# A change to a kernel

A Trainium2 kernel in Tile. Each change is traced through the code before it is run; then its result is given, and at the end why.

## The inputs

The reference program's inputs, by name, type and shape:

~~~text
L0_attn_u: float32 [2, 1024, 1024]
L0_attn_Lambda_ri: float32 [64, 2]
L0_attn_p_ri: float32 [64, 2]
L0_attn_q_ri: float32 [64, 2]
L0_attn_Vc_ri: float32 [64, 64, 2]
L0_attn_Ct_ri: float32 [1, 64, 2]
L0_attn_Bp: float32 [64, 1]
L0_attn_D: float32 [1]
L0_attn_log_step: float32 [1]
L0_ffn_gate_qweight: int32 [128, 2752]
L0_ffn_gate_scales: float32 [8, 2752]
L0_ffn_gate_qzeros: int32 [8, 344]
L0_ffn_gate_g_idx: int32 [1024]
L0_ffn_up_qweight: int32 [128, 2752]
L0_ffn_up_scales: float32 [8, 2752]
L0_ffn_up_qzeros: int32 [8, 344]
L0_ffn_up_g_idx: int32 [1024]
L0_ffn_down_qweight: int32 [344, 1024]
L0_ffn_down_scales: float32 [21, 1024]
L0_ffn_down_qzeros: int32 [21, 128]
L0_ffn_down_g_idx: int32 [2752]
~~~

## The kernel

This version passes the check below. Parts that the changes do not touch are left out, as marked.

~~~python
import math
from contextlib import ExitStack
import concourse.bass as bass
import concourse.tile as tile
from concourse import mybir
from concourse.masks import make_identity
from concourse._compat import with_exitstack
F32 = mybir.dt.float32
BF16 = mybir.dt.bfloat16
I32 = mybir.dt.int32
U8 = mybir.dt.uint8
F32R = mybir.dt.float32r
AF = mybir.ActivationFunctionType
ALU = mybir.AluOpType
AX = mybir.AxisListType
PSUM = bass.MemoryType.PSUM
DRAM = bass.MemoryType.DRAM
P = 128
HID = 1024
INTER = 2752
TOK = 2048
TB = 512
NT = TB // P
NC = HID // P
NF = (INTER + P - 1) // P
GK = 8
GD = 21
TW = 6
WIDE = INTER // P
HALF = INTER - WIDE * P
WAVES = [list(range(3 * w, 3 * w + 3)) for w in range(5)] + [[15, 16], [17, 18], [19, 20]]
STEPS = [(w, g) for w in range(len(WAVES)) for g in range(GK)]
NH = HID // 512
NST = 64
EPS = 1e-5
# ... lines 36 to 38 left out
ROUND = 12582912.0
def width(f):
    return min(P, INTER - f * P)
@with_exitstack
def macaron_s4_kernel(
# ... lines 44 to 60 left out
    up_qz,
    up_idx,
    down_qw,
    down_s,
    down_qz,
    down_idx,
    c_rows,
    c_half,
    c_dft,
    c_eight,
    c_shift,
    c_row,
    out,
):
    nc = tc.nc
    u = u.flatten_outer_dims()
    out = out.flatten_outer_dims()
    const = ctx.enter_context(tc.tile_pool(name="const", bufs=1))
    small = ctx.enter_context(tc.tile_pool(name="small", bufs=2))
    xpool = ctx.enter_context(tc.tile_pool(name="x", bufs=10))
    xtpool = ctx.enter_context(tc.tile_pool(name="xT", bufs=2))
    hpool = ctx.enter_context(tc.tile_pool(name="h", bufs=2 * NF))
    wpool = ctx.enter_context(tc.tile_pool(name="w", bufs=6))
    gpool = ctx.enter_context(tc.tile_pool(name="g", bufs=2))
    ypool = ctx.enter_context(tc.tile_pool(name="y", bufs=4))
    apool = ctx.enter_context(tc.tile_pool(name="acc", bufs=6, space=PSUM))
    ppool = ctx.enter_context(tc.tile_pool(name="ps", bufs=2, space=PSUM))
    dpool = ctx.enter_context(tc.tile_pool(name="dram", bufs=1, space=DRAM))
    def bank(name):
        return ppool.tile([P, 512], F32, tag="ps", name=name)
    def acc(name):
        return apool.tile([P, 512], F32, tag="acc", name=name)
    def t4(name):
        return xpool.tile([P, HID], F32, tag="x", name=name)
    def t2(name, dt=F32):
        return hpool.tile([P, 512], dt, tag="h", name=name)
    ident = const.tile([P, P], F32, tag="ident", name="ident")
    make_identity(nc, ident)
    row_t = const.tile([P, 1], F32, tag="row", name="row_t")
    shift_t = const.tile([P, 1], I32, tag="shift", name="shift_t")
    x = {}
    ln = {}
    def load_x(b, src):
        x[b] = []
        for t in range(NT):
            xt = t4(f"x_{b}_{t}")
            nc.sync.dma_start(xt, src[t])
            x[b].append(xt)
    def rows_of(dram, b):
        return [dram[bass.ds(b * TB + t * P, P), :] for t in range(NT)]
    def moments(b, k, then=None):
        name = f"{b}_{k}"
        stats = small.tile([P, NT, 2, 6], F32, tag="stats", name=f"stats_{name}")
        mv = small.tile([P, NT, 2], F32, tag="mv", name=f"mv_{name}")
        for t in range(NT):
            for i in range(2):
                nc.vector.bn_stats(stats[:, t, i, :], x[b][t][:, bass.ts(i, 512)])
            nc.vector.bn_aggr(mv[:, t, :], stats[:, t, :, :].rearrange("p a s -> p (a s)"))
            if then:
                then(t, mv[:, t, 0:1])
        ve = small.tile([P, NT], F32, tag="ve", name=f"ve_{name}")
        nc.vector.tensor_scalar(ve, mv[:, :, 1], EPS, None, ALU.add)
        r = small.tile([P, NT], F32, tag="r", name=f"r_{name}")
        half = small.tile([P, NT], I32, tag="half", name=f"half_{name}")
        nc.vector.tensor_scalar(half, ve.bitcast(I32), 1, None, ALU.logical_shift_right)
        nc.vector.tensor_scalar(
            r.bitcast(I32), half, -1.0, float(0x5F3759DF), ALU.mult, ALU.add
        )
        ln[b] = (mv, ve, r)
    def deviations(b, k, sign=1.0):
        mv, ve, r = ln.pop(b)
        e = small.tile([P, NT], F32, tag="e", name=f"e_{b}_{k}")
        for three in (3.0, 12.0, 768.0):
            nc.vector.tensor_tensor(e, r, r, ALU.mult)
            nc.vector.tensor_tensor(e, e, ve, ALU.mult)
            nc.vector.scalar_tensor_tensor(r, e, three, r, ALU.subtract, ALU.mult)
        nc.vector.tensor_scalar(r, r, -sign / 8192, None, ALU.mult)
        for t in range(NT):
            ln[b, t] = (mv[:, t, 0:1], r[:, t : t + 1], k)
    def normalized(b, t):
        m, r, k = ln[b, t]
        n = t4(f"xn_{b}_{k}_{t}")
        nc.vector.tensor_scalar(n, x[b][t], m, r, ALU.subtract, ALU.mult)
        return n
    def turned(n, half, name, bank=bank):
        ps = bank(name)
        for k in range(4):
            nc.tensor.transpose(ps[:, bass.ts(k, P)], n[:, bass.ts(4 * half + k, P)], ident)
        return ps.rearrange("p (c t) -> p c t", c=4)
    pieces = {}
    def turn(b, t, n, half, bank=bank):
        k = ln[b, t][2]
        if b not in pieces:
            pieces[b] = [
                xtpool.tile([P, NC, TB], F32R, tag="xT", name=f"xT{w}_{b}_{k}") for w in ("h", "l")
            ]
        hi, lo = (a[:, 4 * half : 4 * half + 4, bass.ts(t, P)] for a in pieces[b])
        ps = turned(n, half, f"pt_{b}_{k}_{t}_{half}", bank)
        nc.scalar.copy(hi, ps)
        nc.vector.tensor_tensor(lo, ps, hi.bitcast(F32), ALU.subtract)
    def warm():
        ps = bank("warm")
        for _ in range(32):
            nc.tensor.transpose(ps[:, :P], ident, ident)
    UNITS = 2 * WIDE + 1
    rat = const.tile([P, UNITS, GK], F32, tag="rat", name="rat")
    ratd = const.tile([P, NC, GD], F32, tag="ratd", name="ratd")
    s_gu = const.tile([P, UNITS, GK], F32, tag="s_gu", name="s_gu")
    s_dn = const.tile([P, NC, GD], F32, tag="s_dn", name="s_dn")
    z_dram = dpool.tile([2 * GK, INTER], BF16, tag="z", name="z_dram")
    zd_dram = dpool.tile([GD, HID], BF16, tag="zd", name="zd_dram")
    ok = const.tile([P, 8], F32, tag="ok", name="ok")
    flag = const.tile([1, 1], I32, tag="flag", name="flag")
    SEG = 8
    SEGD = 4
    def zero_points():
        n, nd = INTER // 8 // SEG, HID // 8 // SEGD
        z = t2("zq").bitcast(I32)[:, : n + nd]
        nc.gpsimd.memset(z, 0)
        for i, src in enumerate((gate_qz, up_qz)):
            own = slice(GK * SEG * i, GK * SEG * (i + 1))
            nc.scalar.dma_start(z[own, :n], src.rearrange("g (s n) -> (g s) n", s=SEG))
        nc.scalar.dma_start(z[: GD * SEGD, n:], down_qz.rearrange("g (s n) -> (g s) n", s=SEGD))
        zi = t4("zi").bitcast(I32)[:, : 8 * (n + nd)]
        for k in range(8):
            nc.vector.tensor_scalar(
# ... lines 187 to 191 left out
                ALU.bitwise_and,
            )
        tab = t2("ztab").bitcast(BF16)[:, : 8 * (n + nd)]
        nc.vector.tensor_scalar(tab, zi, 1.0, None, ALU.add)
        nc.scalar.dma_start(z_dram.rearrange("g (s n) -> (g s) n", s=SEG), tab[:, : 8 * n])
        nc.scalar.dma_start(
            zd_dram.rearrange("g (s n) -> (g s) n", s=SEGD), tab[: GD * SEGD, 8 * n :]
        )
    def inverse(inv, s, name):
        sq = t2(f"sq_{name}")[:, : s.shape[1]]
        nc.vector.tensor_tensor(sq, s, s, ALU.mult)
        nc.vector.scalar_tensor_tensor(inv, sq, 2.0**-60, s, ALU.is_lt, ALU.add)
        nc.vector.reciprocal(inv, inv)
    def scales(k0, k1, queue=nc.sync):
        n = k1 - k0
        row = t4(f"srow_{k0}")
        for m, src in enumerate((gate_s, up_s)):
            queue.dma_start(row[m * GK : (m + 1) * GK, : n * P], src[:, k0 * P : k1 * P])
        ps = bank(f"ps_s{k0}")
        u0, u1 = 2 * k0, 2 * k1
        for k in range(n):
            nc.tensor.transpose(
                ps[:, bass.ts(k, 2 * GK)], row[: 2 * GK, bass.ts(k, P)], ident[: 2 * GK, : 2 * GK]
            )
        if k1 == WIDE:
            row = t2("srow_half")
            for m, src in enumerate((gate_s, up_s)):
                queue.dma_start(row[:GK, m * HALF : (m + 1) * HALF], src[:, WIDE * P :])
            nc.tensor.transpose(ps[:, bass.ts(2 * n, GK)], row[:GK, :P], ident[:GK, :GK])
            u1 = UNITS
        s = s_gu[:, u0:u1]
        flat = lambda a: a.rearrange("p u g -> p (u g)")
        nc.vector.tensor_copy(flat(s), ps[:, : (u1 - u0) * GK])
        inv = t2(f"inv_{k0}")[:, : (u1 - u0) * GK]
        inverse(inv, flat(s), k0)
        own = rat[:, u0:u1]
        inv = inv.rearrange("p (u g) -> p u g", g=GK)
        nc.vector.tensor_tensor(own[:, :, : GK - 1], s[:, :, : GK - 1], inv[:, :, 1:], ALU.mult)
        nc.vector.tensor_copy(own[:, :, GK - 1 :], s[:, :, GK - 1 :])
    def scales_down():
        ps = bank("ps_d")
        for i in range(2):
            row = t2(f"drow_{i}")
            nc.sync.dma_start(row[:GD], down_s[:, bass.ts(i, 512)])
            for k in range(4):
                nc.tensor.transpose(
                    ps[:, bass.ts(4 * i + k, GD)], row[:GD, bass.ts(k, P)], ident[:GD, :GD]
                )
        n = NC * GD
        flat = s_dn.rearrange("p c g -> p (c g)")
        nc.vector.tensor_copy(flat, ps[:, :n])
        inv = t2("inv_d")[:, :n]
        inverse(inv, flat, "d")
        inv = inv.rearrange("p (c g) -> p c g", c=NC)
# ... lines 246 to 249 left out
    def in_range(s, col):
        n = s.shape[1]
        sq = t2(f"rs_{col}")[:, :n]
        nc.vector.tensor_tensor(sq, s, s, ALU.mult)
        for k, (op, lim) in enumerate(((ALU.is_ge, 2.0**-60), (ALU.is_le, 2.0**60))):
            t = t2(f"rg_{col}_{k}")[:, :n]
            nc.vector.tensor_scalar(t, sq, lim, None, op)
            nc.vector.tensor_reduce(ok[:, col + k : col + k + 1], t, AX.X, ALU.min)
    def in_order():
        nc.gpsimd.memset(ok, 1.0)
        in_range(s_gu.rearrange("p u g -> p (u g)"), 0)
        in_range(s_dn.rearrange("p c g -> p (c g)"), 2)
        ix = t4("ix")
        for dst, src, o in ((row_t, c_row, HID - 2), (shift_t.bitcast(F32), c_shift.bitcast(F32), HID - 1)):
            nc.sync.dma_start(ix[:, o : o + 1], src)
# ... lines 265 to 271 left out
        nc.sync.dma_start(raw[full : full + 1, 2, : INTER - full * P], down_idx[full * P :].unsqueeze(0))
        f = t4("ixf")[:32, : 3 * P].rearrange("p (i k) -> p i k", i=3)
        nc.vector.tensor_copy(f, raw)
        nc.vector.tensor_scalar(f, f, float(GD - 1), None, ALU.min)
        want = small.tile([32, 1], F32, tag="want", name="want")
# ... lines 277 to 282 left out
        all_ok = small.tile([P, 1], F32, tag="all_ok", name="all_ok")
        nc.vector.tensor_reduce(all_ok, ok[:, 0:6], AX.X, ALU.min)
        ps = bank("ps_ok")
        nc.tensor.matmul(ps[:1, :1], all_ok, ok[:, 6:7], start=True, stop=True)
        nc.vector.tensor_scalar(flag, ps[:1, :1], P - 0.5, None, ALU.is_lt)
    def units(w):
        got = [2 * f + i for i in range(2) for f in WAVES[w]]
        return got + [2 * WIDE] * (w == len(WAVES) - 1)
    width_of = lambda w: len(units(w)) * P
    w_q = [
        dpool.tile([HID, width_of(w)], F32, tag=f"wq{w}", name=f"wq{w}") for w in range(len(WAVES))
    ]
    wd_q = [dpool.tile([INTER, 512], F32, tag=f"wdq{a}", name=f"wdq{a}") for a in range(NH)]
    def columns(w):
        f0, f1 = WAVES[w][0], WAVES[w][-1] + 1
        got = [(i, f0 * P, f1 * P) for i in range(2)]
        if w == len(WAVES) - 1:
            got += [(i, WIDE * P, INTER) for i in range(2)]
        o = 0
        for i, lo, hi in got:
            yield slice(o, o + hi - lo), i, lo, hi
            o += hi - lo
    packed = {}
    NIBBLES = 0x0F0F0F0F
    def fetch(w):
        raw = t4(f"raw_{w}").bitcast(I32)[:, : width_of(w)]
        for own, i, lo, hi in columns(w):
            nc.sync.dma_start(raw[:, own], (gate_qw, up_qw)[i][:, lo:hi])
        packed[w] = [raw, None]
    def fetch_zeros(w):
        z = t4(f"z_{w}").bitcast(BF16)[:, : width_of(w)]
        for own, i, lo, hi in columns(w):
            src = z_dram[GK * i : GK * i + GK, lo:hi]
            nc.sync.dma_start(z[:, own], src.unsqueeze(1).to_broadcast([GK, 16, hi - lo]))
        packed[w][1] = z
    def bytes_of(raw, even):
        nc.vector.tensor_scalar(even, raw, NIBBLES, None, ALU.bitwise_and)
        nc.vector.tensor_scalar(raw, raw, 4, NIBBLES, ALU.logical_shift_right, ALU.bitwise_and)
        view = lambda a: a.bitcast(U8).rearrange("p (n k) -> p k n", k=4)
        return view(even), view(raw)
    def split(w):
        raw = packed[w][0]
        even = t4(f"even_{w}").bitcast(I32)[:, : width_of(w)]
        packed[w][0] = bytes_of(raw, even)
    def dequantize(w, j):
        parts, z = packed[w]
        q = wpool.tile([P, width_of(w)], F32R, tag="w", name=f"q_{w}_{j}")
        src = parts[j % 2][:, j // 2, :]
        nc.vector.tensor_tensor(q, src, z, ALU.subtract)
        dst = w_q[w].rearrange("(r j) n -> j r n", j=8)[j]
        nc.sync.dma_start(dst, q.bitcast(F32))
        if j == 7:
            packed.pop(w)
    def fetch_down(a, rt):
        n = min(P, INTER // 8 - rt * P)
        cs = bass.ts(a, 512)
        both = t4(f"rawd_{a}_{rt}").bitcast(I32)[:n].rearrange("p (i n) -> p i n", i=2)
        nc.sync.dma_start(both[:, 0], down_qw[rt * P : rt * P + n, cs])
        z = t4(f"zd_{a}_{rt}").bitcast(BF16)[:n, :512]
        g0 = 8 * rt
        full = min(8, GD - g0)
        src = zd_dram[g0 : g0 + full, cs]
        nc.sync.dma_start(z[: 16 * full], src.unsqueeze(1).to_broadcast([full, 16, 512]))
        if n > 16 * full:
            rest = n - 16 * full
            nc.sync.dma_start(z[16 * full :], zd_dram[GD - 1 : GD, cs].to_broadcast([rest, 512]))
        packed[a, rt] = (both, z)
    def split_down(a, rt):
        both, z = packed[a, rt]
        packed[a, rt] = (bytes_of(both[:, 0], both[:, 1]), z)
    def dequantize_down(a, rt, j):
        parts, z = packed[a, rt]
        n = z.shape[0]
        q = wpool.tile([P, 512], F32R, tag="w", name=f"qd_{a}_{rt}_{j}")[:n]
        nc.vector.tensor_tensor(q, parts[j % 2][:, j // 2, :], z, ALU.subtract)
        rows = wd_q[a][8 * P * rt : 8 * P * rt + 8 * n]
        nc.sync.dma_start(rows.rearrange("(r j) n -> j r n", j=8)[j], q.bitcast(F32))
        if j == 7:
            packed.pop((a, rt))
    def first_weights(up, dn, at):
        for w in range(1, len(WAVES)):
            s0 = 8 * w - 12
            at(up, max(0, s0 - 3), lambda w=w: (fetch(w), fetch_zeros(w)))
            at(up, max(0, s0 - 1), lambda w=w: split(w))
            for j in range(8):
                s = s0 + j if w > 1 else j // 2
                at(up, s, lambda w=w, j=j: dequantize(w, j))
        s0 = len(STEPS) - 12
        when = lambda n: (up, s0 + n) if n < 12 else (dn, (5 * (n - 12)) // 6)
        for n in range(6 * 8):
            k, j = divmod(n, 8)
            a, rt = divmod(k, 3)
            if j == 0:
                at(*when(max(0, n - 3)), lambda a=a, rt=rt: fetch_down(a, rt))
                at(*when(max(0, n - 1)), lambda a=a, rt=rt: split_down(a, rt))
            at(*when(n), lambda a=a, rt=rt, j=j: dequantize_down(a, rt, j))
    AHEAD = 3
    def load_w(j, s):
        w, g = STEPS[s]
        t = wpool.tile([P, width_of(w)], F32R, tag="w", name=f"w_{j}_{s}")
        nc.sync.dma_start(t.bitcast(F32), w_q[w][bass.ts(g, P), :])
        return t
    def load_down(j, a, f):
        t = wpool.tile([P, 512], F32R, tag="w", name=f"wd_{j}_{a}_{f}")
        m = width(f)
        for o in range(0, P, m):
            nc.sync.dma_start(t[o : o + m].bitcast(F32), wd_q[a][f * P : f * P + m, :])
        return t
    h = {}
    def scaled(on_act, dst, src, sc):
        if on_act:
            nc.scalar.activation(dst, src, AF.Copy, scale=sc)
        else:
            nc.vector.tensor_tensor(dst, src, sc.to_broadcast([P, TB]), ALU.mult)
    def gate_up(j, b, hooks):
        hi, lo = pieces.pop(b)
        ps = {}
        ready = {s: load_w(j, s) for s in range(AHEAD)}
        for s, (wi, g) in enumerate(STEPS):
            if s + AHEAD < len(STEPS):
                ready[s + AHEAD] = load_w(j, s + AHEAD)
            for hook in hooks.get(s, ()):
                hook()
            w = ready.pop(s)
            fs = WAVES[wi]
            n = len(fs)
            order = [(2 * f + i, i * n + u) for u, f in enumerate(fs) for i in range(2)]
            if wi == len(WAVES) - 1:
                order.append((2 * WIDE, 2 * n))
            for pos, (unit, col) in enumerate(order):
                if g == 0:
                    ps[unit] = acc(f"pg_{j}_{unit}")
                p = ps[unit]
                for k, part in enumerate((lo, hi)):
                    nc.tensor.matmul(
                        p,
                        w[:, bass.ts(col, P)],
                        part[:, g, :],
                        start=(g == 0 and k == 0),
                        stop=(g == GK - 1 and k == 1),
                        skip_group_check=True,
                    )
                if g < GK - 1:
                    on_act = unit % 2 == 0 or (j == 0 and pos == 1)
                    if unit == 2 * WIDE:
                        on_act = g % 2 == 0
                    scaled(on_act, p, p, rat[:, unit, g : g + 1])
                elif unit == 2 * WIDE:
                    gated_half(j, ps.pop(unit))
                elif unit % 2:
                    gated(j, unit // 2, ps.pop(unit - 1), ps.pop(unit))
    def gated(j, f, pg, pu):
        g = gpool.tile([P, TB], F32, tag="g", name=f"g_{j}_{f}")
        nc.scalar.activation(g, pg, AF.Silu, scale=rat[:, 2 * f, GK - 1 :])
        hf = gpool.tile([P, TB], F32, tag="hf", name=f"hf_{j}_{f}")
        last = rat[:, 2 * f + 1, GK - 1 :]
        nc.vector.scalar_tensor_tensor(hf, pu, last, g, ALU.mult, ALU.mult)
        hi = hpool.tile([P, TB], F32R, tag="h", name=f"hh_{j}_{f}")
        nc.gpsimd.tensor_copy(hi, hf)
        lo = hpool.tile([P, TB], F32R, tag="h", name=f"hl_{j}_{f}")
        nc.gpsimd.tensor_tensor(lo, hf, hi.bitcast(F32), ALU.subtract)
        h[f] = (hi, lo)
    def gated_half(j, p):
        last = rat[:, 2 * WIDE, GK - 1 :]
        low, high = slice(0, HALF), slice(HALF, P)
        g = gpool.tile([P, TB], F32, tag="g", name=f"g_{j}_half")
        nc.scalar.activation(g[high], p[low], AF.Silu, scale=last[low])
        hf = gpool.tile([P, TB], F32, tag="hf", name=f"hf_{j}_half")
        nc.vector.scalar_tensor_tensor(hf[high], p[high], last[high], g[high], ALU.mult, ALU.mult)
        both = hpool.tile([P, TB], F32R, tag="h", name=f"hb_{j}")
        nc.vector.tensor_copy(both[high], hf[high])
        nc.vector.tensor_tensor(both[low], hf[high], both[high].bitcast(F32), ALU.subtract)
        h[WIDE] = (both,)
    yT = {}
    def down(j, b, hooks):
        steps = [(a, f) for a in range(NH) for f in range(NF)]
        ready = {d: load_down(j, *steps[d]) for d in range(AHEAD)}
        for d, (a, f) in enumerate(steps):
            if d + AHEAD < len(steps):
                ready[d + AHEAD] = load_down(j, *steps[d + AHEAD])
            for hook in hooks.get(d, ()):
                hook()
            w = ready.pop(d)
            if f == 0:
                ps = [acc(f"po_{j}_{a}_{c}") for c in range(4)]
            for c in range(4):
                for k, part in enumerate(reversed(h[f])):
                    nc.tensor.matmul(
                        ps[c],
                        w[:, bass.ts(c, P)],
                        part,
                        start=(f == 0 and k == 0),
                        stop=(f == NF - 1),
                        skip_group_check=True,
                    )
                on_act = c % 2 == 0 or (j == 0 and c == 1 and f % 4 < 3)
                if f < GD - 1:
                    scaled(on_act, ps[c], ps[c], ratd[:, 4 * a + c, f : f + 1])
                elif f == NF - 1:
                    y = ypool.tile([P, TB], F32, tag="y", name=f"y_{j}_{a}_{c}")
                    scaled(on_act, y, ps[c], ratd[:, 4 * a + c, GD - 1 :])
                    yT[a, c] = y
        h.clear()
    def back(b, a, t):
        ps = bank(f"pb_{b}_{a}_{t}")
        for c in range(4):
            nc.tensor.transpose(ps[:, bass.ts(c, P)], yT[a, c][:, bass.ts(t, P)], ident)
        part = x[b][t][:, bass.ts(a, 512)]
        nc.vector.tensor_tensor(part, part, ps, ALU.add)
    toeplitz = const.tile([P, HID], F32, tag="toeplitz", name="toeplitz")
    k_dram = dpool.tile([1, P - 1 + HID], F32, tag="k", name="k_dram")
    s4 = {}
    def s4_poles():
        vc = t4("s4_vc").rearrange("p (c m) -> p c m", c=8)
        free = vc[:, 4:8, :].rearrange("p c m -> p (c m)")
        used = [0]
        def tiny(n=1, dt=F32):
            used[0] += n
            return free[:, used[0] - n : used[0]].bitcast(dt)
        vec = tiny(8).rearrange("p (v c) -> p v c", c=2)
        vcr = vc[:, 0:2, :].rearrange("p c m -> p (c m)")[:, : 2 * NST]
# ... lines 504 to 510 left out
        nc.sync.dma_start(ls, log_step.partition_broadcast(P))
        rows = [t4("s4_sin"), t4("s4_cos")]
        for i in range(2):
            nc.sync.dma_start(rows[i], c_rows[i].partition_broadcast(P))
# ... lines 515 to 533 left out
        nc.vector.tensor_scalar(neg, vec[:, 0, :], -1.0, None, ALU.mult)
        dr = t4("s4_dr")
        nc.scalar.activation(dr, cs, AF.Copy, scale=neg[:, 0:1])
        di = sn
        nc.scalar.activation(di, sn, AF.Copy, scale=alpha)
        yield
        nc.vector.scalar_tensor_tensor(di, cs, neg[:, 1:2], di, ALU.mult, ALU.add)
# ... lines 541 to 543 left out
        yield
        sq = t4("s4_sq")
        nc.vector.tensor_tensor(sq, di, di, ALU.mult)
        yield
# ... lines 548 to 584 left out
    def s4_roots():
        ps = bank("s4_sums")
        for c in range(NC):
            nc.tensor.matmul(
                ps[:, 8 * c : 8 * c + 8],
                s4["poles"][:, bass.ts(c, P)],
# ... lines 591 to 593 left out
            )
        work = t4("s4_work")
        used = [0]
        def tiny(n):
            used[0] += n
            return work[:, used[0] - n : used[0]]
        sums = tiny(8 * NC).rearrange("p (c k) -> p c k", k=8)
        nc.vector.tensor_copy(sums.rearrange("p c k -> p (c k)"), ps[:, : 8 * NC])
# ... lines 602 to 610 left out
        def op(o, l, r, f):
            if o not in tmp:
                tmp[o] = tiny(NC)
            nc.vector.tensor_tensor(tmp[o], l, r, f)
            return tmp[o]
        mul, add, sub = ALU.mult, ALU.add, ALU.subtract
        yield
# ... lines 618 to 645 left out
    def s4_response():
        tables = [t4("s4_tc"), t4("s4_ts")]
        for i in range(2):
            nc.sync.dma_start(tables[i], c_dft[:, i, :])
        ps = bank("s4_k")
        for r in range(8):
            for i in range(2):
                nc.tensor.matmul(
                    ps[:, r : r + 1],
                    tables[i].rearrange("p (a r) -> p r a", r=8)[:, r, :],
# ... lines 656 to 658 left out
                )
        k = t4("s4_response")
        d, none = k[:1, 8:9], k[:1, P : 2 * P - 1]
        nc.sync.dma_start(d, dskip.unsqueeze(0))
# ... lines 663 to 668 left out
    def s4_toeplitz():
        both = [t4("s4_rows"), t4("s4_turn")]
        rows, turn = both[0], both[1][:, :P]
        nc.gpsimd.memset(turn, 0.0)
        nc.gpsimd.affine_select(
            out=turn,
            in_=turn,
            pattern=[[1, P]],
            compare_op=ALU.not_equal,
# ... lines 678 to 680 left out
        )
        first = k_dram[:]
        nc.sync.dma_start(rows, bass.AP(first.tensor, first.offset, [[1, P], [1, HID]]))
        for i in range(NH):
            ps = bank(f"s4_t{i}")
# ... lines 686 to 691 left out
    def s4_tables():
        yield from s4_poles()
        yield
        yield from s4_roots()
        yield
        s4_response()
        yield
        s4_toeplitz()
    def convolve(b, t, lhsT, name):
        for nh in range(2):
# ... lines 702 to 704 left out
            for c in range(last + 1):
                lo = max(P * c, 512 * nh)
                nc.tensor.matmul(
# ... lines 708 to 710 left out
                    start=(c == 0),
                    stop=(c == last),
                )
            part = x[b][t][:, bass.ts(nh, 512)]
            nc.vector.tensor_tensor(part, part, ps, ALU.add)
    def turn_whole(n, name):
        s = t4(name).rearrange("p (c t) -> p c t", c=NC)
        for half in range(2):
            ps = turned(n, half, f"{name}_{half}")
            dst = s[:, 4 * half : 4 * half + 4, :]
            if half:
                nc.vector.tensor_copy(dst, ps)
            else:
                nc.scalar.copy(dst, ps)
        return s
    def general():
        w_f = [
            dpool.tile([P, 2, NC, width(f)], F32, tag=f"wf{f}", name=f"wf{f}") for f in range(NF)
        ]
        wd_f = [dpool.tile([width(f), HID], F32, tag=f"wdf{f}", name=f"wdf{f}") for f in range(NF)]
        def one_hot(dst, idx_dram, n, groups, packed, name):
            raw = t4(f"ix_{name}")
            i = raw[:, :n].bitcast(I32)
            nc.sync.dma_start(i, idx_dram.partition_broadcast(P))
            f = t4(f"if_{name}")[:, :n]
            nc.vector.tensor_copy(f, i)
            neg = raw[:, :n]
# ... lines 738 to 744 left out
        def gather_table(dst, s_dram, z_dram, groups, n, name):
            s = t4(f"s_{name}")[:, :n]
            nc.gpsimd.memset(s, 0.0)
            for k in range(3):
                nc.sync.dma_start(s[32 * k : 32 * k + groups, :], s_dram)
            z = small.tile([P, P], I32, tag="z", name=f"z_{name}")[96:P, : n // 8]
# ... lines 751 to 759 left out
            for k in range(1, 3):
                for lo in range(k, 3):
                    rows = slice(32 * lo, 32 * lo + 32)
                    nc.vector.tensor_tensor(s[rows, :], s[rows, :], dst[rows, :], ALU.subtract)
                    nc.vector.tensor_copy(dst[rows, :], s[rows, :])
        def table(s_dram, z_dram, groups, n, name):
            tab = t2(f"tab_{name}").bitcast(BF16)
            gather_table(tab[:, :n], s_dram, z_dram, groups, n, name)
            return tab
        def weights(part, lhsT_of, rhs_of, n, parts, name):
            view = lambda ps: ps[: part.shape[0], : n * parts]
            for what, rows, op in (("z", slice(96, P), ALU.subtract), ("s", slice(0, 96), ALU.mult)):
                ps = bank(f"p{what}_{name}")
                for k in range(parts):
                    lhsT = lhsT_of(k)[rows]
                    nc.tensor.matmul(
                        ps[: lhsT.shape[1], k * n : (k + 1) * n],
                        lhsT,
# ... lines 778 to 780 left out
                    )
                src = part.bitcast(I32) if what == "z" else part
                nc.vector.tensor_tensor(part, src, view(ps), op)
        oh = []
        for i, ix in enumerate((gate_idx, up_idx)):
            o = t2(f"oh_{i}").bitcast(BF16)
            one_hot(o, ix, HID, GK, True, f"{i}")
            oh.append(o)
        for f in range(NF):
# ... lines 790 to 798 left out
            for i, src in enumerate((gate_qw, up_qw)):
                qw = t2(f"qw_{f}_{i}").bitcast(I32)[:, :m]
                nc.sync.dma_start(qw, src[:, f * P : f * P + m])
                for a in range(2):
                    w = t2(f"w1_{f}_{i}_{a}")[:, : 4 * m]
                    for j in range(4):
                        nc.vector.tensor_scalar(
# ... lines 806 to 825 left out
        for c0 in range(0, INTER, HID):
            n = min(HID, INTER - c0)
            o = t2(f"ohd_{c0}").bitcast(BF16)
            one_hot(o[:, :n], down_idx[c0 : c0 + n], n, GD, False, f"d{c0}")
            ohd.append(o)
        for f in range(NF):
            m = width(f)
            wd = t4(f"wd1_{f}")
            wi = wd.bitcast(I32)[:m]
            for k in range(8):
# ... lines 836 to 849 left out
        def packed_rows(n, t, xt, name):
            for half in range(2):
                ps = bank(f"{name}_{t}_{half}")
                for k in range(4):
                    src = n.rearrange("p (r j) -> p j r", j=NC)[:, 4 * half + k, :]
                    nc.tensor.transpose(ps[:, bass.ts(k, P)], src, ident)
                for k in range(4):
                    nc.vector.tensor_copy(xt[4 * half + k][:, bass.ts(t, P)], ps[:, bass.ts(k, P)])
        def feed_forward(b, k):
            moments(b, k)
            deviations(b, k)
            xt = [t2(f"xt_{b}_{k}_{c}") for c in range(NC)]
            for t in range(NT):
                packed_rows(normalized(b, t), t, xt, f"pp_{b}_{k}")
            hs = []
            for f in range(NF):
                m = width(f)
                got = []
                for i in range(2):
                    ps = acc(f"pf_{b}_{k}_{f}_{i}")
                    for a in range(2):
                        w = t2(f"wl_{b}_{k}_{f}_{i}_{a}").rearrange("p (j n) -> p j n", j=4)
                        w = w[:, :, :m]
                        nc.sync.dma_start(w, w_f[f][:, i, 4 * a : 4 * a + 4, :])
                        for j in range(4):
                            c = 4 * a + j
                            nc.tensor.matmul(
                                ps[:m], w[:, j, :], xt[c], start=(c == 0), stop=(c == NC - 1)
                            )
                    got.append(ps)
                g = gpool.tile([P, TB], F32, tag="g", name=f"gf_{b}_{k}_{f}")
                nc.scalar.activation(g[:m], got[0][:m], AF.Silu)
                hf = t2(f"hf_{b}_{k}_{f}")
                nc.vector.tensor_tensor(hf[:m], g[:m], got[1][:m], ALU.mult)
                hs.append(hf)
            for t0 in range(0, NT, 2):
                ps = {(t, nh): acc(f"pd_{b}_{k}_{t}_{nh}") for t in (t0, t0 + 1) for nh in range(2)}
                for f in range(NF):
                    m = width(f)
                    wd = t4(f"wdl_{b}_{k}_{t0}_{f}")
                    nc.sync.dma_start(wd[:m], wd_f[f])
                    for (t, nh), p in ps.items():
                        nc.tensor.matmul(
                            p,
                            hs[f][:m, bass.ts(t, P)],
# ... lines 895 to 901 left out
        for _ in s4_tables():
            pass
        for b in range(TOK // TB):
# ... lines 905 to 907 left out
            deviations(b, 2)
            for t in range(NT):
                s = turn_whole(normalized(b, t), f"gt_{b}_{t}")
                convolve(b, t, lambda c: s[:, c, :], f"g{b}_{t}")
            feed_forward(b, 3)
            for t, dst in enumerate(rows_of(out, b)):
                nc.sync.dma_start(dst, x[b][t])
            x.pop(b)
    x_dram = [dpool.tile([P, HID], F32, tag=f"xs{t}", name=f"xs{t}") for t in range(TOK // P)]
    saved = lambda b: x_dram[b * NT : (b + 1) * NT]
    JOBS = [(0, 1), (1, 1), (0, 3), (1, 3), (2, 1), (3, 1), (2, 3), (3, 3)]
    def fast():
        for j, (b, k) in enumerate(JOBS):
            prev = JOBS[j - 1] if j else None
            after = JOBS[j + 1] if j + 1 < len(JOBS) else None
            up, dn = {}, {}
            def at(hooks, s, f):
                hooks.setdefault(s, []).append(f)
            if prev:
                pb, pk = prev
                for t in range(NT):
                    at(up, t, lambda t=t: back(pb, 1, t))
                if pk == 1:
                    late = 30 if j == 1 else 0
                    at(up, 4, lambda: moments(pb, 2))
                    at(up, 5, lambda: deviations(pb, 2))
                    s4x, s4n = {}, {}
                    def norm(t):
                        s4n[t] = normalized(pb, t)
                    def swap(t):
                        s4x[t] = turn_whole(s4n.pop(t), f"st_{pb}_{t}")
                    def conv(t):
                        s = s4x.pop(t)
                        convolve(pb, t, lambda c: s[:, c, :], f"{pb}_{t}")
                    for t in range(NT):
                        at(up, late + 8 + 4 * t, lambda t=t: norm(t))
                        at(up, late + 10 + 4 * t, lambda t=t: swap(t))
                        at(up, late + 12 + 4 * t, lambda t=t: conv(t))
                    at(up, late + 27, lambda: moments(pb, 3))
                    at(up, late + 28, lambda: deviations(pb, 3))
                    def save():
                        for t, dst in enumerate(saved(pb)):
                            nc.sync.dma_start(dst, x[pb][t])
                    at(up, late + 28, save)
                else:
                    def store():
                        for t, dst in enumerate(rows_of(out, pb)):
                            nc.sync.dma_start(dst, x[pb][t])
                        x.pop(pb)
                    at(up, 4, store)
            if j == 0:
                for s, k0, k1 in ((2, 3, 11), (12, 11, 19), (20, 19, WIDE)):
                    at(up, s, lambda k0=k0, k1=k1: scales(k0, k1))
                at(up, 28, scales_down)
                first_weights(up, dn, at)
            if j == 1:
                tables = s4_tables()
                for s in range(2, 42):
                    at(up, s, lambda: next(tables, None))
            if j == 2:
                at(up, 30, in_order)
            if after:
                ab, ak = after
                if ak == 1:
                    at(up, 55 if j == 0 else 6, lambda: load_x(ab, rows_of(u, ab)))
                    stage, o = (dn, 0) if j == 0 else (up, 44)
                    at(stage, o, lambda: moments(ab, 1))
                    at(stage, o + 1, lambda: deviations(ab, 1))
                an = {}
                def anorm(t):
                    an[t] = normalized(ab, t)
                o = 3 if j == 0 else 0
                for t in range(NT):
                    at(dn, o + 1 + 4 * t, lambda t=t: anorm(t))
                    at(dn, o + 2 + 4 * t, lambda t=t: turn(ab, t, an[t], 0))
                    at(dn, o + 4 + 4 * t, lambda t=t: turn(ab, t, an[t], 1))
            at(dn, 21, lambda: load_x(b, rows_of(u, b) if k == 1 else saved(b)))
            for t in range(NT):
                at(dn, NF + 5 + 4 * t, lambda t=t: back(b, 0, t))
            gate_up(j, b, up)
            down(j, b, dn)
        b = JOBS[-1][0]
        for t, dst in enumerate(rows_of(out, b)):
            back(b, 1, t)
            nc.sync.dma_start(dst, x[b][t])
    zero_points()
    x[0] = [t4(f"x_0_{t}") for t in range(NT)]
    for t, src in enumerate(rows_of(u, 0)):
        nc.sync.dma_start(x[0][t], src)
        if t == 1:
            fetch(0)
    warm()
    scales(0, 3, nc.scalar)
    split(0)
    fetch_zeros(0)
    first = []
    def less_mean(t, m):
        n = t4(f"xn_0_1_{t}")
        nc.scalar.activation(n, x[0][t], AF.Identity, bias=m, scale=-1.0)
        first.append(n)
    moments(0, 1, less_mean)
    deviations(0, 1, -1.0)
    for i in range(8):
        dequantize(0, i)
    for t in range(NT):
        nc.scalar.activation(first[t], first[t], AF.Copy, scale=ln[0, t][1])
        turn(0, t, first[t], 0, acc)
    for t in range(NT):
        turn(0, t, first[t], 1)
    x.pop(0)
    fast()
    x.clear()
    other = nc.values_load(flag)
    with tc.If(other > 0):
        general()
_INS = [
    "L0_attn_u",
    "L0_attn_Lambda_ri",
    "L0_attn_p_ri",
    "L0_attn_q_ri",
    "L0_attn_Vc_ri",
    "L0_attn_Ct_ri",
    "L0_attn_Bp",
    "L0_attn_D",
# ... lines 1032 to 1045 left out
_OUTS = [((2, 1024, 1024), "float32")]
def _constants():
    import numpy as _np
    L = HID
# ... lines 1050 to 1052 left out
    half = _np.stack([_np.cos(a), _np.sin(a)]).reshape(2, NC, P).transpose(2, 0, 1)
    turn = 2 * _np.pi * ((_np.arange(P)[:, None] * k[None, :]) % L) / L
    dft = _np.stack([_np.cos(turn), _np.sin(turn)], axis=1)
    e = _np.arange(8)
    r = (e[:, None, None] - e[None, :, None]) * e[None, None, :]
# ... lines 1058 to 1060 left out
    f = lambda v: _np.ascontiguousarray(v, dtype=_np.float32)
    return {
        "c_rows": f(rows),
        "c_half": f(half),
# ... lines 1065 to 1069 left out
def kernel(**inputs):
    import numpy as _np
    import concourse.bacc as _bacc
    import concourse.tile as _tile
    from concourse import mybir as _mybir
    from concourse.bass_utils import run_bass_kernel_spmd as _run
    nc = _bacc.Bacc("TRN2", target_bir_lowering=False, num_devices=1)
# ... lines 1077 to 1079 left out
    for name, a in given.items():
        arrays[f"in_{name}_dram"] = a
        args.append(
            nc.dram_tensor(
# ... lines 1084 to 1086 left out
    for i, (shape, dtype) in enumerate(_OUTS):
        dt = _mybir.dt.from_np(_np.dtype(dtype))
        args.append(nc.dram_tensor(f"out_{i}_dram", shape, dt, kind="ExternalOutput").ap())
# ... lines 1090 to 1092 left out
    got = tuple(r.results[0][f"out_{i}_dram"] for i in range(len(_OUTS)))
    return got[0]
~~~

## The check

Each version is built for the chip and then run in the instruction-level simulator with its race detector on. The run must end, and the outputs must be finite and agree with the reference within bounds. A version can fail by a data race, a semaphore race, a deadlock, NaN or inf, wrong values, a read of memory that it has not written, or a refusal by the build. The simulator fills memory that was never written with NaN and refuses most reads of bytes that still belong to an earlier tile. Tile gives a tile its slot at its first write; tiles of one tag take their slots in the order in which the code first writes them, while other ready work may be reordered; a deadlock over slots is found when the kernel is built.

## Change 1, to the kernel above

~~~diff
--- before.py
+++ after.py
@@ -73,6 +73,20 @@
     out,
 ):
     nc = tc.nc
+    def in_written_order(*engines):
+        last = {}
+        for ins in list(nc.cur_bb.bb.instructions):
+            if ins.engine in engines:
+                if ins.engine in last:
+                    tc.add_manual_dep(
+                        ins,
+                        last[ins.engine],
+                        mybir.DependencyInfo(
+                            mybir.DependencyClass.NoSync, mybir.DependencyReason.DATA
+                        ),
+                        reason="written order",
+                    )
+                last[ins.engine] = ins.name
     u = u.flatten_outer_dims()
     out = out.flatten_outer_dims()
     const = ctx.enter_context(tc.tile_pool(name="const", bufs=1))
@@ -158,10 +172,6 @@
         ps = turned(n, half, f"pt_{b}_{k}_{t}_{half}", bank)
         nc.scalar.copy(hi, ps)
         nc.vector.tensor_tensor(lo, ps, hi.bitcast(F32), ALU.subtract)
-    def warm():
-        ps = bank("warm")
-        for _ in range(32):
-            nc.tensor.transpose(ps[:, :P], ident, ident)
     UNITS = 2 * WIDE + 1
     rat = const.tile([P, UNITS, GK], F32, tag="rat", name="rat")
     ratd = const.tile([P, NC, GD], F32, tag="ratd", name="ratd")
@@ -204,7 +214,7 @@
         nc.vector.reciprocal(inv, inv)
     def scales(k0, k1, queue=nc.sync):
         n = k1 - k0
-        row = t4(f"srow_{k0}")
+        row = t4(f"srow_{k0}") if n > 4 else t2(f"srow_{k0}")
         for m, src in enumerate((gate_s, up_s)):
             queue.dma_start(row[m * GK : (m + 1) * GK, : n * P], src[:, k0 * P : k1 * P])
         ps = bank(f"ps_s{k0}")
@@ -302,6 +312,7 @@
         for i, lo, hi in got:
             yield slice(o, o + hi - lo), i, lo, hi
             o += hi - lo
+    first_tile = wpool.tile([P, width_of(0)], F32R, tag="w", name="w_0_0")
     packed = {}
     NIBBLES = 0x0F0F0F0F
     def fetch(w):
@@ -310,7 +321,7 @@
             nc.sync.dma_start(raw[:, own], (gate_qw, up_qw)[i][:, lo:hi])
         packed[w] = [raw, None]
     def fetch_zeros(w):
-        z = t4(f"z_{w}").bitcast(BF16)[:, : width_of(w)]
+        z = t2(f"z_{w}").bitcast(BF16)[:, : width_of(w)]
         for own, i, lo, hi in columns(w):
             src = z_dram[GK * i : GK * i + GK, lo:hi]
             nc.sync.dma_start(z[:, own], src.unsqueeze(1).to_broadcast([GK, 16, hi - lo]))
@@ -331,6 +342,8 @@
         nc.vector.tensor_tensor(q, src, z, ALU.subtract)
         dst = w_q[w].rearrange("(r j) n -> j r n", j=8)[j]
         nc.sync.dma_start(dst, q.bitcast(F32))
+        if w == 0:
+            nc.sync.dma_start(first_tile[j:P:8].bitcast(F32), q[: P // 8].bitcast(F32))
         if j == 7:
             packed.pop(w)
     def fetch_down(a, rt):
@@ -365,7 +378,7 @@
             at(up, max(0, s0 - 3), lambda w=w: (fetch(w), fetch_zeros(w)))
             at(up, max(0, s0 - 1), lambda w=w: split(w))
             for j in range(8):
-                s = s0 + j if w > 1 else j // 2
+                s = s0 + j if w > 1 else (1, 2, 3, 3, 4, 4, 5, 5)[j]
                 at(up, s, lambda w=w, j=j: dequantize(w, j))
         s0 = len(STEPS) - 12
         when = lambda n: (up, s0 + n) if n < 12 else (dn, (5 * (n - 12)) // 6)
@@ -378,6 +391,8 @@
             at(*when(n), lambda a=a, rt=rt, j=j: dequantize_down(a, rt, j))
     AHEAD = 3
     def load_w(j, s):
+        if j == s == 0:
+            return first_tile
         w, g = STEPS[s]
         t = wpool.tile([P, width_of(w)], F32R, tag="w", name=f"w_{j}_{s}")
         nc.sync.dma_start(t.bitcast(F32), w_q[w][bass.ts(g, P), :])
@@ -395,7 +410,7 @@
         else:
             nc.vector.tensor_tensor(dst, src, sc.to_broadcast([P, TB]), ALU.mult)
     def gate_up(j, b, hooks):
-        hi, lo = pieces.pop(b)
+        hi, lo = pieces[b]
         ps = {}
         ready = {s: load_w(j, s) for s in range(AHEAD)}
         for s, (wi, g) in enumerate(STEPS):
@@ -423,7 +438,7 @@
                         skip_group_check=True,
                     )
                 if g < GK - 1:
-                    on_act = unit % 2 == 0 or (j == 0 and pos == 1)
+                    on_act = unit % 2 == 0 or (j == 0 and pos == 1 and g % 4 < 3)
                     if unit == 2 * WIDE:
                         on_act = g % 2 == 0
                     scaled(on_act, p, p, rat[:, unit, g : g + 1])
@@ -431,6 +446,7 @@
                     gated_half(j, ps.pop(unit))
                 elif unit % 2:
                     gated(j, unit // 2, ps.pop(unit - 1), ps.pop(unit))
+        pieces.pop(b)
     def gated(j, f, pg, pu):
         g = gpool.tile([P, TB], F32, tag="g", name=f"g_{j}_{f}")
         nc.scalar.activation(g, pg, AF.Silu, scale=rat[:, 2 * f, GK - 1 :])
@@ -959,6 +975,8 @@
                 for s, k0, k1 in ((2, 3, 11), (12, 11, 19), (20, 19, WIDE)):
                     at(up, s, lambda k0=k0, k1=k1: scales(k0, k1))
                 at(up, 28, scales_down)
+                for t in range(NT):
+                    at(up, t, lambda t=t: turn(0, t, first[t], 1))
                 first_weights(up, dn, at)
             if j == 1:
                 tables = s4_tables()
@@ -985,6 +1003,8 @@
             for t in range(NT):
                 at(dn, NF + 5 + 4 * t, lambda t=t: back(b, 0, t))
             gate_up(j, b, up)
+            if j == 0:
+                in_written_order(mybir.EngineType.DVE)
             down(j, b, dn)
         b = JOBS[-1][0]
         for t, dst in enumerate(rows_of(out, b)):
@@ -996,24 +1016,26 @@
         nc.sync.dma_start(x[0][t], src)
         if t == 1:
             fetch(0)
-    warm()
-    scales(0, 3, nc.scalar)
-    split(0)
     fetch_zeros(0)
     first = []
     def less_mean(t, m):
         n = t4(f"xn_0_1_{t}")
         nc.scalar.activation(n, x[0][t], AF.Identity, bias=m, scale=-1.0)
         first.append(n)
+        if t == 1:
+            split(0)
+        if t == 2:
+            scales(0, 3, nc.scalar)
     moments(0, 1, less_mean)
     deviations(0, 1, -1.0)
     for i in range(8):
         dequantize(0, i)
-    for t in range(NT):
-        nc.scalar.activation(first[t], first[t], AF.Copy, scale=ln[0, t][1])
-        turn(0, t, first[t], 0, acc)
-    for t in range(NT):
-        turn(0, t, first[t], 1)
+    for t in range(NT + 1):
+        if t < NT:
+            nc.scalar.activation(first[t], first[t], AF.Copy, scale=ln[0, t][1])
+        if t:
+            turn(0, t - 1, first[t - 1], 0, acc)
+    in_written_order(mybir.EngineType.Activation)
     x.pop(0)
     fast()
     x.clear()
~~~

### Trace

1. The hunks in the diff's order.
 - `in_written_order`: NoSync edges between successive instructions of one engine.
 - `warm` removed: one `ps` bank, 32 transposes.
 - `scales`: `row` is `t2` when `n <= 4` (tag `h`, 44 slots).
 - `first_tile`: `[128, 768]` F32R, tag `w`, 6 slots.
 - `fetch_zeros`: moves from tag `x` to tag `h`.
 - `dequantize`: a second DMA into `first_tile[j:P:8]` when `w == 0`.
 - `first_weights`: steps for `w == 1` become `(1, 2, 3, 3, 4, 4, 5, 5)[j]`.
 - `load_w`: returns `first_tile` for job 0, step 0.
 - `gate_up`: `pieces.pop(b)` moves to the end; `on_act` gains `g % 4 < 3`.
 - `fast`: second-half turns become hooks 0 to 3 of job 0; a DVE ordering call follows `gate_up`.
 - Prologue: `split(0)` and `scales(0, 3)` move into `less_mean`; transposes are staggered; an Activation ordering call is added.

2. Direction of the edges. Does `tc.add_manual_dep(ins, last[...])` make the later instruction wait, or the earlier one? The first argument is the instruction that receives the dependency and the second names its predecessor, matching the helper that adds an edge "to" an instruction "from" those queued behind it. `last` always names an earlier instruction in the list, so every edge points backward in written order. Such edges cannot make a cycle with data edges, which also point backward, provided each tag has enough slots in written order. How a NoSync edge merges with a data edge on the same pair is builder behaviour not printed, and nothing is built on it.

3. Tag `x`, 10 slots, prologue. First writes run `zi`, `x_0_0`, `x_0_1`, `raw_0`, `x_0_2`, `x_0_3`, `xn_0`, `xn_1`, `even_0`, `xn_2`, `xn_3`: 11 tiles. `zi` has its last read in the `tab` instruction, written before all of the others, so at most 10 are live. At job 0, step 0 the four `first` tiles remain, with `raw_1` and `even_1`; step 1 adds `raw_2`, step 2 the `srow_3` row, step 3 `even_2`. That is at most 9 even with nothing released, so it fits.

4. Tag `h`. Does `z_w` fit in a `t2`? Its widest use is 768 BF16 = 1536 bytes against 2048, so it does. Can the pool of 44 overflow? `z_7` is fetched at step 41 and last read at step 51. By then waves 0 to 5, that is 17 columns and 34 tiles, hold `h`. 34 plus one `z` and a few temporaries is below 44. The `srow_0` row needs 3 * 128 = 384 columns of 512 and `srow_19` needs 256. No overflow follows.

5. `first_tile`. `w_q[0]` row `8r + j` comes from partition `r` of `q`. Rows 0 to 127 need `r` = 0 to 15, which is `q[: P // 8]`, sent to partitions `j, j+8, ..., j+120`. For j = 0 that is 0 to 120, for j = 7 it is 7 to 127; the eight DMAs cover all 128. The step of 8 lies in dim 0, where the Trainium skill's DMA page takes the partition from. Both sides are 16 by 768 FP32. Every write is traced in `dequantize(0, i)` before `gate_up`, so the step-0 matmuls have a recorded producer for each row.

6. Tag `w`, 6 slots. After the eight prologue tiles only `first_tile` is live. At step 1 the live tiles are `w_0_1` to `w_0_4` and one `q`: five. At step 3 the two `q` tiles follow one another, each released by its DMA. The pool closes at 5 or 6.

7. `pieces` and the delayed turns. Does step 0 read a half not yet turned? Its matmuls read `part[:, g, :]` with g = 0, in the first half, filled by `turn(0, t - 1, first[t - 1], 0, acc)` for t = 1 to 4. The second half, chunks 4 to 7, is first read at step 4; hooks 0 to 3 have turned all four token tiles. During the hooks `b not in pieces` is false because the pop is now at the end, so the hooks write the same two tiles. `ln[0, t]` is still present and `first` is filled before `fast()`. This closes.

8. PSUM. The first-half turns use four `acc` tiles, all read before the six `pg` tiles of wave 0. The hook turns use `ps`, with two slots. Removing `warm` removes no producer, since nobody reads its bank. The `on_act` edit only sends g = 3 of `pos == 1` to VectorE, which may read and write FP32 PSUM; `rat` is SBUF.

9. New times for wave 1. The list gives j = 0 at step 1, 1 at 2, 2 and 3 at 3, 4 and 5 at 4, 6 and 7 at 5. When is `w_q[1]` first read? `STEPS[8]` is `(1, 0)`, since `GK` = 8. With `AHEAD` = 3, `ready[s + AHEAD] = load_w(j, s + AHEAD)` traces that load at s = 5. In the loop body this line stands before `for hook in hooks.get(s, ()): hook()`. So at s = 5 the written order is:
 - the DMA reads `w_q[1][bass.ts(0, P), :]`, rows 0 to 127;
 - then `dequantize(1, 6)` and `dequantize(1, 7)` write rows `8r + 6` and `8r + 7`.

 Within rows 0 to 127, 32 rows (6, 7, 14, 15, ..., 126, 127) have no writer when the load is traced. The old formula `j // 2` put j = 7 at step 3, two steps before the load.

10. Could something else cover those rows? The extra DMA is guarded by `w == 0`, and `load_w` takes `first_tile` only for `j == s == 0`. `w_q[1]` is a DRAM tile with its own tag `wq1`, written only by `dequantize(1, ·)`. Dependencies follow written order, so the later writes must wait for the load as write-after-read. The load is therefore ordered before them, which makes this no race and no cycle. The new DVE ordering cannot move those writes ahead of the load.

11. Effect. Those DRAM bytes were never written in this run, so the simulator holds NaN there. The load copies NaN into 32 partitions of `w_0_8`. At step 8 each matmul of wave 1 contracts over all 128 partitions, so every element of units 6 to 11 becomes NaN in PSUM. The other waves are sound: for w = 2 the last dequantize is at step 11 and the load of step 16 is traced at 13; for w = 7 it is 51 against 53. Step 9's load, traced at s = 6, also follows the step-5 hooks.

12. Weighing. The certain fault on every schedule is the step-5 load of `w_q[1]` ahead of its last two dequantized slices. The DRAM tile's bytes belong to no earlier tile, so a refusal over another tile's bytes does not apply; the missing rows show themselves as NaN. A report as a read of unwritten memory is the nearest alternative. The slot counts, edge direction and `first_tile` coverage all closed. The forecast is NaN on the way, from the wave-1 matmuls of job 0.

Verdict before the run: it produces NaN or inf (chance of passing: 4 in 100).

### Result

The version produced NaN or inf.

~~~text
NonfiniteError: wq1_103 has 24576 nan elements, 25%
~~~

## Trying a fix

Step 9 found it: the message's `wq1` tile is `w_q[1]`, and 24576 is 32 unwritten rows times 768 columns, 25% of the 128 rows loaded. A repair must trace all eight slices by step 4; retiming them keeps the lookahead load and the later start.

~~~diff
--- before.py
+++ after.py
@@ -379,5 +379,5 @@
             at(up, max(0, s0 - 1), lambda w=w: split(w))
             for j in range(8):
-                s = s0 + j if w > 1 else (1, 2, 3, 3, 4, 4, 5, 5)[j]
+                s = s0 + j if w > 1 else (1, 1, 2, 2, 3, 3, 4, 4)[j]
                 at(up, s, lambda w=w, j=j: dequantize(w, j))
         s0 = len(STEPS) - 12
~~~

Slices 6 and 7 now come at step 4, so the load traced at step 5 reads 128 written rows. Each step traces at most two slices, as `j // 2` did: at step 4 `w_0_4` to `w_0_7` and two `q` tiles fill exactly six slots. `raw_1` and `even_1` end sooner. The remaining risk is a fault later in the run, such as a race among the delayed turns, which the NaN stopped from showing. Chance of passing: 88 in 100.

The patched version passed the check.

The run confirms the cure: every slice of `w_q[1]` is traced before the load that reads it (the patched version was not run on a chip). No order is added; slices 1 to 7 give up one step. "must trace all eight slices by step 4" is too strong: putting the hook loop above the load in `gate_up` would also write them first, though for all jobs. The counts of two slices a step and six slots leave out wave 2: `s0` is 4 for w = 2, so step 4 also traces `dequantize(2, 0)`. Three `q` tiles then stand beside `w_0_4` to `w_0_7`, seven tiles for six slots, and they fit because each `q` gives its slot back once its DMA has read it.

## Why change 1 failed

The rule comes from the code and Tile's dependency tracking: a read gets the writers traced before it, and the later writes wait behind it. Before the change `j // 2` protected these lines, ending at step 3.

A chip would be harmed too (not run): the same order makes the load take whatever HBM holds in those rows, and the wave-1 matmuls contract over them.

The trace in hindsight. Steps 9 and 10 decided it: the step-5 load stands before the step-5 hooks, and nothing else writes `w_q[1]`. One detail in step 12 is false: "NaN on the way, from the wave-1 matmuls of job 0"; the message names the DRAM tile, so the NaN was found there, at the load's read. The course that step 11 gives, NaN copied into `w_0_8` and then spread to PSUM, is likewise not what the message reports. The slot totals of steps 3 and 4 and the loop steps 11, 13, 51 and 53 hold on recount. Step 6's "5 or 6" is incomplete: it leaves out `q_2_0` at loop step 4 and `q_2_1` at loop step 5, where seven tiles of tag `w` are traced and the fit rests on a `q` being released by its DMA. Step 2 inferred the argument direction of `tc.add_manual_dep` from how edges are named, since the printed code does not show it; the failing and the patched version both keep those calls and neither deadlocked in the build. The patched version also settles the slot, PSUM and `first_tile` doubts under this check.

To carry over. When producer hooks are rescheduled against a prefetch in a traced loop, compare the last producer's step with the step that issues the prefetch, consumer step minus the lookahead, and check whether the load or the hooks come first inside that iteration.
